# A change to a kernel

A Trainium2 kernel in raw Bass. Each change is traced through the code before it is run; then its result is given, and at the end why.

## The inputs

From the reference program:

~~~python
kernel_name = 'mk_xattn_ffn_d4_seqx_r4_e49ff5'
~~~

The reference program's inputs, by name, type and shape:

~~~text
x: float32 [8, 256, 256]
ctx_2048: float32 [8, 256, 512]
mask_BxS2_if0: int32 [8, 256]
mask_BxS2_fk1: float32 [8, 256]
L0_xattn_W_in: float32 [256, 256]
L0_xattn_b_in: float32 [256]
L0_xattn_g_res: float32 [256]
L0_xattn_g_init: float32 [512]
L0_ffn_g_info: float32 [12, 2, 256]
L0_ffn_W_qkv: float32 [256, 768]
L0_ffn_W_proj: float32 [256, 256]
L0_ffn_b_proj: float32 [256]
L1_xattn_w_qkv: float32 [768, 256]
L1_xattn_w_proj: float32 [256, 256]
L1_xattn_b_proj: float32 [256]
L1_ffn_router_w: float32 [8, 256]
L1_ffn_w1: float32 [256, 3072]
L1_ffn_w2: float32 [3072, 256]
L2_xattn_Wq: float32 [256, 1024]
L2_xattn_Wkv: float32 [512, 2048]
L2_xattn_null_kv: float32 [2, 64]
L2_xattn_Wout: float32 [1024, 256]
L2_xattn_ln_scale: float32 [256]
L2_xattn_ln_bias: float32 [256]
L2_ffn_k0: bool [512, 1024]
L2_ffn_k1: bool [1024, 1024]
L2_ffn_k2: bool [1024, 256]
L2_ffn_s0: float32 []
L2_ffn_s1: float32 []
L2_ffn_s2: float32 []
L3_xattn_W_src: float32 [512, 512]
L3_xattn_b_src: float32 [512]
L3_xattn_W_tgt: float32 [256, 256]
L3_xattn_b_tgt: float32 [256]
L3_xattn_W_out: float32 [256, 512]
L3_xattn_b_out: float32 [256]
L3_ffn_in_proj_w: float32 [768, 256]
L3_ffn_in_proj_b: float32 [768]
L3_ffn_out_proj_w: float32 [256, 256]
L3_ffn_out_proj_b: float32 [256]
L3_ffn_ln1_g: float32 [256]
L3_ffn_ln1_b: float32 [256]
L3_ffn_ln2_g: float32 [256]
L3_ffn_ln2_b: float32 [256]
L3_ffn_wg: float32 [256, 8]
L3_ffn_w1: float32 [8, 256, 1024]
L3_ffn_b1: float32 [8, 1024]
L3_ffn_w2: float32 [8, 1024, 256]
L3_ffn_b2: float32 [8, 256]
~~~

## The kernel

This version passes the check below. Parts that the changes do not touch are left out, as marked.

~~~python
from contextlib import ExitStack
import math
import numpy as np
import concourse.bass as bass
from concourse import mybir
STAGES = 8
F32 = mybir.dt.float32
BF16 = mybir.dt.bfloat16
F32R = mybir.dt.float32r
I32 = mybir.dt.int32
U32 = mybir.dt.uint32
U8 = mybir.dt.uint8
# ... lines 13 to 16 left out
B, N, D = 8, 256, 256
T = B * N
P = 128
KD = D // P
GT = 512
NG = T // GT
DC = 512
KC = DC // P
# ... lines 25 to 63 left out
def feature_rows(w):
    return w.rearrange("(k p) m -> p k m", p=P)
def build(nc, A, out):
    top = ExitStack()
    with top:
        g = Program()
        g.nc, g.A = nc, A
        def sb(name, shape, dt=F32, ctx=top):
            return ctx.enter_context(nc.sbuf_tensor(name, shape, dt))
        g.used = []
        def sem(name):
            s = nc.alloc_semaphore(name=name)
            g.used.append(s)
            return s
        def end_layer(clear):
            if clear:
                nc.clear_and_free_semaphores(g.used)
                nc.all_engine_barrier()
                g.used = []
        g.sb, g.sem = sb, sem
        g.bank = [top.enter_context(nc.psum_tensor(f"bank{i}", [P, 512], F32)) for i in range(8)]
# ... lines 85 to 90 left out
        g.ln_cent = sb("ln_cent", [P, NG, KD, GT])
        g.ln_sq = sb("ln_sq", [P, 2, KD, GT])
# ... lines 93 to 100 left out
        if STAGES >= 1:
            depool_layer(g)
            end_layer(False)
        if STAGES >= 2:
            register_attention_layer(g)
            end_layer(True)
# ... lines 107 to 118 stand in the diff
        if STAGES >= 7:
            masked_attention_layer(g)
            end_layer(False)
        if STAGES >= 8:
            position_attention_layer(g, out)
            end_layer(True)
def hold_pool(g, po):
    return po.tensor_tensor(g.pool_hold[:], g.eps5[:], g.eps6[:], ALU.add)
def start_phase(g):
    nc = g.nc
    loaded = g.sem("start_loaded")
    g.made = made = nc.alloc_semaphore(name="start_made")
    with nc.Block() as block:
        @block.sync
        def _(sp):
            sp.dma_start(g.cst[:], g.A["const"]).then_inc(loaded, 16)
            sp.wait_ge(loaded, 16)
# ... lines 136 to 141 left out
def layer_norm_phase(g, tag, src=None, dst=None, gain=None, shift=None, resid=None, rms_gain=None, eps=None,
                     prefetch=None, prepare=None, by_position=False, loaded=None, aside=None, store=None):
# ... lines 144 to 148 left out
    (mean_ready, mean_copied, mean_spread, centred, squared, var_ready, rooted, inverted, inv_spread, scaled, shifted,
     added, folded, table_set) = (g.sem(f"{tag}_{n}") for n in (
         "mean_ready", "mean_copied", "mean_spread", "centred", "squared", "var_ready", "rooted", "inverted",
         "inverse_spread", "scaled", "shifted", "added", "gain_folded", "root_table"))
    def part(t, gi):
        return t[:, :, gi * GT:(gi + 1) * GT]
    with nc.Block() as block:
        if prefetch is not None or store is not None:
            @block.sync
            def _(sp):
                if prefetch is not None:
                    prefetch(sp)
                if store is not None:
                    stored = g.sem(f"{tag}_stored")
                    for gi in range(NG):
                        sp.wait_ge(added, KD * (gi + 1))
                        sp.dma_start(part(feature_rows(store), gi), part(dst, gi)).then_inc(stored, 16)
# ... lines 166 to 179 left out
        def _(pe):
# ... lines 181 to 195 left out
            def variances(gi):
                pe.wait_ge(squared, gi + 1)
                chunk_sums(g.bank[4 + gi], P, g.ln_sq[:, gi % 2]).then_inc(var_ready, 1)
# ... lines 199 to 203 left out
            if loaded is not None:
                pe.wait_ge(loaded, 16)
# ... lines 206 to 217 left out
        def _(act):
            def square(gi):
# ... lines 220 to 222 left out
                act.activation(g.ln_sq[:, gi % 2], g.ln_cent[:, gi], ACT.Square).then_inc(squared, 1)
# ... lines 224 to 232 left out
            def copy_mean(gi):
                act.wait_ge(mean_ready, gi + 1)
                act.activation(g.ln_mean[:, gi], g.bank[4 + gi][:, 0:P], ACT.Copy).then_inc(mean_copied, 1)
# ... lines 236 to 253 left out
        def _(v):
            def centre(gi):
                v.wait_ge(mean_spread, gi + 1)
                v.tensor_tensor(g.ln_cent[:, gi], part(src, gi),
                                g.bank[gi % 2][:].unsqueeze(1).to_broadcast([P, KD, GT]), ALU.subtract).then_inc(centred, 1)
# ... lines 259 to 289 left out
def depool_layer(g):
    nc, A = g.nc, g.A
    ident, iota, chan = g.c("ident"), g.c("iota"), g.c("chan")
    with ExitStack() as ctx:
        sb = lambda n, s, dt=F32: g.sb("dp_" + n, s, dt, ctx)
# ... lines 295 to 313 left out
        lens_in, x_in, small_in, step, turned, hits, counted = (g.sem("dp_" + n) for n in (
            "lens_loaded", "x_loaded", "weights_loaded", "step", "ends_turned", "hits", "counted"))
        patches_in = [g.sem(f"dp_patches_loaded{gi}") for gi in range(NG)]
        summed = g.sem("dp_squares_summed")
        with nc.Block() as block:
            @block.sync
            def _(sp):
                sp.dma_start(lens[:], A["mask_BxS2_if0"]).then_inc(lens_in, 16)
                sp.dma_start(g.X[:], feature_rows(A["x"])).then_inc(x_in, 16)
                sp.dma_start(gres[:], A["L0_xattn_g_res_col"]).then_inc(small_in, 16)
                sp.dma_start(W[:], feature_rows(A["L0_xattn_W_in"])).then_inc(small_in, 16)
# ... lines 325 to 385 left out
        plugged, lated, aged, decayed, rooted, inverted, scaled, out_ready, added = (g.sem("dq_" + n) for n in (
            "plug_spread", "late", "aged", "decayed", "rooted", "inverted", "patches_scaled", "out_ready", "added"))
        with nc.Block() as block:
# ... lines 389 to 435 left out
            def _(v):
# ... lines 437 to 455 left out
                def add(gi):
                    v.wait_ge(out_ready, gi + 1)
                    for m in range(KD):
                        x = g.X[:, m, gi * GT:(gi + 1) * GT]
# ... lines 460 to 472 left out
                    add(gi)
                v.wait_ge(added, KD * NG)
# ... lines 475 to 481 stand in the diff
    VR = 2 if GA == 4 else 1
    R = VR * len(groups)
    NR = B * R
    per = len(groups[0][0])
    W = per * keys
    KC = 1 if own_keys else keys // P
    NB = per * KC
# ... lines 489 to 493 left out
    sb = lambda n, s, dt=F32: g.sb(f"{tag}_{n}", s, dt, ctx)
# ... lines 495 to 497 left out
    if not divide:
# ... lines 499 to 503 left out
    (scored, maxed, exped, turned, copied_v, copied_a, ready, freed_v, freed_a, valued, inverted, widened, scaled) = (
        g.sem(f"{tag}_{n}") for n in ("scored", "maxed", "exped", "turned", "copied_by_vector", "copied_by_scalar",
                                      "shared_ready", "freed_by_vector", "freed_by_scalar", "valued", "inverted",
                                      "widened", "scaled"))
    ld = [g.sem(f"{tag}_loaded{j}") for j in range(2)] if n_loads else None
    S = [g.bank[u] for u in range(4)]
# ... lines 510 to 512 left out
    exp_table = g.sem(f"{tag}_exp_table")
    SC = 2 if reg is not None else 1
    if divide:
        sums = sb("sums", [P, 2, 4 * per])
        inv = sb("inv", [P, 2, 4 * per])
        divided = g.sem(tag + "_divided")
    if null is not None:
# ... lines 520 to 522 left out
        null_taken = g.sem(tag + "_null_taken")
    if reg is not None:
# ... lines 525 to 532 left out
        reg_made, reg_maxed, reg_inverted = (g.sem(f"{tag}_{n}") for n in ("reg_queries", "reg_maxed", "reg_inverted"))
    def local(h):
        return h % HF
    def unit(n, u):
        r = n % R
        return (r % 2, u, groups[r // 2][u]) if GA == 4 else (u // 2, u % 2, groups[r][u % 2])
# ... lines 539 to 545 stand in the diff
        uses = []
        if not divide and 2 <= n < NR + 2 and (n - 2) % RF == RF - 1:
            uses.append(("spread", (n - 2) // RF))
        if n >= R + 2 and (n - R - 2) % R == 0:
            uses.append(("project", (n - R - 2) // R))
        if null is not None and n >= R + 1 and (n - R - 1) % R == 0:
            uses.append(("null", (n - R - 1) // R))
# ... lines 553 to 559 stand in the diff
        if use[0] == "front":
            return front[use[2]][0]
        if use[0] == "reg":
            return ("a", "v", "v", "v")[use[2]]
        return {"project": "v", "spread": "a", "null": "a", "null_product": "v"}[use[0]]
    ready_at, freed_at, counts = {}, {}, {"v": 0, "a": 0}
    for n, use in enumerate(order):
        ready_at[use] = n + 1
        counts[freer(use)] += 1
        freed_at[use] = counts[freer(use)]
    def wait_freed(eng, use):
# ... lines 571 to 577 stand in the diff
        n = ready_at[use] - 1
        return g.bank[n % 4] if n < len(first) else M
    with nc.Block() as block:
        @block.sync
        def _(sp):
            if n_loads:
                for b in range(B):
                    if b >= 2:
                        if stack is not None:
                            stack.move_queries(sp, b)
                        load_after(sp, b - 2, ready, ready_at, valued, R)
# ... lines 589 to 596 left out
        def _(po):
            def split_keys_and_queries(b):
                wait_freed(po, ("front", b, 0))
# ... lines 600 to 603 left out
                stack.split_keys(po, b, slice(0, N))
                wait_freed(po, ("front", b, 1))
                stack.split_keys(po, b, slice(N, 2 * N))
            for n in range(NR):
                f, r2 = divmod(n, RF)
                if stack is not None and n % R == 0 and n // R + 1 < B:
                    split_keys_and_queries(n // R + 1)
                if null is not None:
                    b, r = divmod(n, R)
                    if r == 0 and b >= 2:
                        po.wait_ge(ready, ready_at[("null", b - 2)])
                    po.wait_ge(divided, 4 * n + 4)
                    po.tensor_copy(pn[:, b % 2, :, 2 * r:2 * r + 2],
                                   prob[:, n % 2, :, keys - 1].rearrange("p (i a) -> p i a", a=2)).then_inc(null_taken, 1)
# ... lines 618 to 623 left out
        def _(pe):
# ... lines 625 to 652 left out
            def turn(n, f):
                fill = FILLS * n + f
                last = f if NB == 4 else 2 * f + 1
                pe.wait_ge(divided if divide else exped, 4 * n + last + 1)
# ... lines 657 to 663 left out
            def values(w):
# ... lines 665 to 686 left out
            def shared(use):
# ... lines 688 to 705 left out
                elif use[0] == "project":
# ... lines 707 to 709 left out
                    if null is not None:
                        wait_freed(pe, ("null", b))
# ... lines 712 to 743 left out
                mm.then_inc(ready, 1)
# ... lines 745 to 774 left out
        def _(act):
# ... lines 776 to 790 left out
            def copy_turned(n, f):
                act.wait_ge(turned, FILLS * n + f + 1)
                o = pT[:, n // 2 % 2, 4 * f:4 * f + 4, n % 2] if GA == 4 else pT[:, n % 2, :, f]
                act.activation(o, TB[f % 2][:].rearrange("p (j q) -> p j q", j=4), ACT.Copy).then_inc(copied_a, 1)
            def shared(use):
# ... lines 796 to 801 left out
                else:
                    act.wait_ge(ready, ready_at[use])
# ... lines 804 to 843 left out
        def _(v):
# ... lines 845 to 890 left out
            def shared(use):
                bank = shared_bank(use)
                if use[0] == "reg" and use[2] == 0:
                    v.wait_ge(ready, ready_at[use])
# ... lines 895 to 897 left out
                v.wait_ge(ready, ready_at[use])
# ... lines 899 to 953 left out
def register_attention_layer(g):
    nc, A = g.nc, g.A
    with ExitStack() as ctx:
        sb = lambda n, s, dt=F32: g.sb("ra_" + n, s, dt, ctx)
# ... lines 958 to 960 left out
        wl, wp = g.sem("rs_weights"), g.sem("ra_weights")
        qm = sb("qm", [P, T], BF16)
        km = sb("km", [P, B, 2, N], BF16)
        with ExitStack() as inner:
# ... lines 965 to 971 left out
            step = g.sem("rs_made")
            def prefetch(sp):
                sp.dma_start(info[:], A["L0_info_col"]).then_inc(wl, 16)
                sp.dma_start(Wqkv[:], feature_rows(A["L0_ffn_W_qkv"])).then_inc(wl, 16)
                sp.dma_start(Wp[:], feature_rows(A["L0_ffn_W_proj"])).then_inc(wp, 16)
# ... lines 977 to 1014 left out
            (q_ready, q_copied, q_squared, gain_ready, gain_made, dots, norms, rooted, inverted, ratio, sim_ready, fin,
             ends_turned, range_ready, rows_made, rows_spread, q_rows) = (g.sem("rs_" + n) for n in (
                "q_ready", "q_copied", "q_squared", "gain_ready", "gain_made", "dots", "norms", "rooted", "inverted",
                "ratio", "sim_ready", "class_step", "ends_turned", "range_ready", "rows_made", "rows_spread", "query_rows"))
            with nc.Block() as block:
# ... lines 1020 to 1063 left out
                def _(act):
# ... lines 1065 to 1072 left out
                    for i in range(4):
                        act.wait_ge(rows_spread, i + 1)
                        act.activation(qm[:, i * GT:(i + 1) * GT], g.bank[i][:], ACT.Copy).then_inc(q_rows, 1)
                @block.vector
                def _(v):
# ... lines 1078 to 1081 left out
                    for n in range(KD * NG):
                        v.wait_ge(q_ready, n + 1)
                        v.tensor_copy(q[:, n % KD, n // KD * GT:(n // KD + 1) * GT], g.bank[n % 4][:]).then_inc(q_copied, 1)
# ... lines 1085 to 1120 left out
        kk = sb("k", [P, 2, KD, N])
# ... lines 1122 to 1124 left out
        made, cleared = g.sem("ra_made"), g.sem("ra_cleared")
# ... lines 1126 to 1134 left out
        front = qkv_front(g, Wqkv, qz, g.c("even16"), lambda b: kk[:, b % 2], lambda b: vz[:, b % 2],
# ... lines 1136 to 1200 left out
class HalfStack:
    def __init__(self, g, sb, keys):
        self.keys = keys
# ... lines 1204 to 1207 left out
        self.queries_split, self.keys_split = g.sem("ca_queries_split"), g.sem("ca_keys_split")
        self.queries_moved = [g.sem(f"ca_queries_moved{j}") for j in range(2)]
        self.keys_moved = [g.sem(f"ca_keys_moved{j}") for j in range(2)]
# ... lines 1211 to 1243 left out
def context_attention_layer(g):
    nc, A = g.nc, g.A
    with ExitStack() as ctx:
        sb = lambda n, s, dt=F32: g.sb("ca_" + n, s, dt, ctx)
# ... lines 1248 to 1251 left out
        kk = sb("k", [P, 2, KD, 2 * N])
        vv = sb("v", [P, 2, 4, 2 * D])
        wl, zeroed = g.sem("ca_weights"), g.sem("ca_zeroed")
        stack = HalfStack(g, sb, kk)
        def prefetch(sp):
            sp.dma_start(Wqkv[:], feature_rows(A["L1_xattn_w_qkv"])).then_inc(wl, 16)
            sp.dma_start(Wp[:], feature_rows(A["L1_xattn_w_proj"])).then_inc(wl, 16)
            sp.dma_start(bias[:], A["L1_xattn_b_proj_col"]).then_inc(wl, 16)
        def prepare(po):
            for j in range(2):
                po.memset(vv[:, j, 2:4], 0.0).then_inc(zeroed, 1)
            po.wait_ge(zeroed, 2)
        layer_norm_phase(g, "n1x", prefetch=prefetch, prepare=prepare)
        def load(sp, b):
            yield sp.dma_start(kk[:, b % 2, :, 0:N], feature_rows(A["ctx"][0:D, b * N:(b + 1) * N]))
            yield sp.dma_start(vv[:, b % 2, 0:2],
                               A["ctx_values"][b * N:(b + 1) * N, :].rearrange("(t p) d -> p t d", p=P))
        def load_after(sp, b, ready, ready_at, valued, R):
# ... lines 1270 to 1272 left out
        front = qkv_front(g, Wqkv, None, None, lambda b: kk[:, b % 2, :, N:2 * N], lambda b: vv[:, b % 2, 2:4])
# ... lines 1274 to 1282 left out
        def take_keys(act, bank, b):
            if b >= 3:
                act.wait_ge(stack.keys_split, 4 * (b - 2))
            return act.activation(kk[:, b % 2, :, N:2 * N], bank[:].rearrange("p (m n) -> p m n", m=KD), ACT.Copy)
        front[0] = ("v", front[0][1], take_queries, False)
        front[1] = ("a", front[1][1], take_keys, False)
# ... lines 1289 to 1293 left out
        def k_of(h, i, b):
            s = 32 * ((h % 8) // 2)
            return kk[s:s + 32, 0, h // 8, :] if b == 0 else stack.k_halves[s:s + 32, b % 2, h // 8, h % 2, :]
        groups = [[[8 * m + 2 * a + odd] for a in range(4)] for m in range(2) for odd in range(2)]
        attention_stream(g, ctx, "ca", 16, 16, groups, 2 * N, front, (0, 4, 6), q_of, k_of,
# ... lines 1299 to 1305 stand in the diff
    first_col = [sum(WIDTHS[:e]) for e in range(E)]
    FC = WIDTH // P
    RW = D + 4
    ident = g.c("ident")
    sent = nc.dram_tensor("rf_sent", (NT * P, RW), F32).ap()
    back = nc.dram_tensor("rf_back", (2 * T + NT * P, D), F32).ap()
    with ExitStack() as ctx:
        sb = lambda n, s, dt=F32: g.sb("rf_" + n, s, dt, ctx)
        W1 = sb("W1", [P, KD, E, WIDTH])
        W2 = sb("W2", [P, E, FC, D])
# ... lines 1316 to 1322 stand in the diff
        again8 = sb("again8", [P, E])
        steps = sb("steps", [P, 16])
# ... lines 1325 to 1331 stand in the diff
        run = sb("run", [P, E, TT])
        m1, m2, best, den = (sb(n, [P, TT]) for n in ("m1", "m2", "best", "den"))
        slotf = sb("slotf", [P, 2, TT])
# ... lines 1335 to 1337 left out
        begun = sb("begun", [P, NT, E])
        tile_expert = sb("tile_expert", [P, NT])
        tile_index = sb("tile_index", [P, NT], I32)
        meta = sb("meta", [P, NT, 4])
        is_first, empty, other, weight, part2, row = (sb(n, [P, NT]) for n in ("is_first", "empty", "other", "weight",
                                                                             "part2", "row"))
        dest = sb("dest", [P, NT], U32)
# ... lines 1345 to 1350 stand in the diff
            return rows[:, 8 * j + 4 * c:8 * j + 4 * c + 4, 0:D]
# ... lines 1352 to 1357 stand in the diff
             "rows_copied", "slots_made", "rows_numbered", "held", "rows_sent", "meta_loaded", "addressed",
             "inputs_turned", "inputs_copied", "hidden", "rectified", "squared", "output", "weighted", "first_weights",
             "second_weights", "returns_added", "returns_turned", "merged"))
        ldx = [g.sem(f"rf_inputs{j}") for j in range(4)]
        out_sent = [g.sem(f"rf_returned{j}") for j in range(3)]
        ldr = [g.sem(f"rf_returns{j}") for j in range(2)]
        def prefetch(sp):
            sp.wait_ge(blank, 1)
# ... lines 1366 to 1380 stand in the diff
            po.memset(again8[:], 1.0).then_inc(made, 1)
            po.tensor_scalar(steps[:], g.c("iota")[:, 0:16], float(P), None, ALU.mult).then_inc(made, 1)
            po.tensor_copy(tiles[:], g.c("iota")[:, 0:NT]).then_inc(made, 1)
            po.tensor_scalar(rows[:, :, D + 3], g.c("token"), 1.0 - T, None, ALU.add).then_inc(numbered, 1)
            for e in range(4):
                po.memset(W1[:, :, e, 256:512], 0.0).then_inc(padded, 1)
                po.memset(W2[:, e, 2:4], 0.0).then_inc(padded, 1)
# ... lines 1388 to 1391 left out
            po.tensor_scalar(spare[:], spare[:], 2.0 * T + 1.0, None, ALU.add).then_inc(made, 1)
            po.wait_ge(made, 9)
        layer_norm_phase(g, "n1f", prefetch=prefetch, prepare=prepare)
# ... lines 1395 to 1400 stand in the diff
                    if i >= 4:
                        sp.wait_ge(tn, i - 3)
                    sp.dma_start(xin[:, i % 4], sent[i * P:(i + 1) * P, 0:D]).then_inc(ldx[i % 4], 16)
                for j in range(3):
                    sp.wait_ge(out_sent[j], 16 * (NT // 3))
                for gi in range(NG):
                    if gi >= 2:
                        sp.wait_ge(ret_turned, gi - 1)
                    for c in range(2):
                        at = c * T + gi * GT
                        sp.dma_start(ret(gi % 2, c), back[at:at + GT, :].rearrange("(t p) d -> p t d", p=P))\
                          .then_inc(ldr[gi % 2], 16)
            @block.gpsimd
            def _(po):
                po.wait_ge(zs, 16 * (NT // 3))
                po.wait_ge(slots_made, 2)
                po.wait_ge(numbered, 4)
                po.wait_ge(row_copied, TT // 2)
                hold_pool(g, po).then_inc(held, 1)
                for c in range(2):
                    for t in range(TT):
                        po.indirect_dma_start(sent, bass.IndirectOffsetOnAxis(ap=slot[:, c, t:t + 1], axis=0), rows[:, t], None)\
                          .then_inc(sent_all, 16)
                po.wait_ge(addressed, 10)
                for i in range(NT):
# ... lines 1426 to 1431 left out
            def _(pe):
                pe.wait_ge(router, 16)
                for k in range(KD):
                    for gi in range(NG):
                        mm = pe.matmul(g.bank[0][32 * gi:32 * gi + 32, :], Wr[:, k], g.XN[:, k, gi * GT:(gi + 1) * GT],
                                       start=(k == 0), stop=(k == KD - 1), skip_group_check=True)
                mm.then_inc(logits, 1)
                for q in range(TT // 2):
                    if q == 2:
                        pe.wait_ge(laid, 1)
                        for j in range(4):
                            mm = pe.transpose(g.bank[3][:, j * P:(j + 1) * P], lgT[:, j * P:(j + 1) * P], ident)
                        mm.then_inc(lg_turned, 1)
                    if q >= 4:
                        pe.wait_ge(row_copied, q - 3)
# ... lines 1447 to 1463 left out
                def hidden(i):
# ... lines 1465 to 1468 left out
                    for c in range(FC):
                        for k in range(KD):
                            mm = pe.matmul(g.bank[2 + i % 2][:, c * P:(c + 1) * P], w1[:, i % 2, k, c * P:(c + 1) * P],
                                           xT[:, i % 2, k], start=(k == 0), stop=(k == KD - 1), skip_group_check=True)
                    mm.then_inc(hp, 1)
                def output(i):
# ... lines 1475 to 1477 left out
                        pe.wait_ge(yc, i - 1)
                    for c in range(FC):
# ... lines 1480 to 1485 stand in the diff
                hidden(0)
                for i in range(NT):
                    if i + 2 < NT:
                        inputs(i + 2)
                    if i + 1 < NT:
# ... lines 1491 to 1499 left out
                                              ret(gi % 2, 0)[:, t, m * P:(m + 1) * P], ident)
                    mm.then_inc(ret_turned, 1)
# ... lines 1502 to 1508 stand in the diff
                        act.activation(prob[:].rearrange("p (g j) e -> p j g e", g=NG),
                                       g.bank[3][:].rearrange("p (j g e) -> p j g e", j=4, g=NG)[:, :, :, 0:E], ACT.Exp,
                                       scale=-1.0).then_inc(taken, 1)
# ... lines 1512 to 1517 stand in the diff
                def copy_weights(i):
                    if i >= 2:
                        act.wait_ge(yp, i - 1)
                    e = act.value_load(tile_index[0:1, i:i + 1], min_val=0, max_val=E - 1)
                    act.activation(w2[:, i % 2].rearrange("p c d -> p (c d)"),
                                   W2[:, ds(e, 1)].rearrange("p o c d -> p (o c d)"), ACT.Copy).then_inc(w2c, 1)
                def copy_inputs(i):
# ... lines 1525 to 1527 left out
                    act.activation(xT[:, i % 2].rearrange("p k n -> p (k n)"), g.bank[i % 2][:, 0:D], ACT.Copy)\
# ... lines 1529 to 1539 left out
                for i in range(NT):
                    if i + 2 < NT:
                        copy_inputs(i + 2)
                    if i + 1 < NT:
                        rectify(i + 1)
                    if i + 2 < NT:
                        copy_weights(i + 2)
            @block.vector
            def _(v):
                spread = lambda t: t[:].unsqueeze(2).to_broadcast([P, TT, E])
                rev = rev8[:].unsqueeze(1).to_broadcast([P, TT, E])
                v.wait_ge(taken, 1)
# ... lines 1552 to 1610 left out
                v.tensor_tensor(begun[:], tiles[:].unsqueeze(2).to_broadcast([P, NT, E]),
                                start8[:].unsqueeze(1).to_broadcast([P, NT, E]), ALU.is_ge).then_inc(st, 1)
# ... lines 1613 to 1628 left out
                v.wait_ge(addressed, 8)
                v.tensor_tensor(weight[:], weight[:], part2[:], ALU.add).then_inc(addressed, 1)
                v.scalar_tensor_tensor(dest[:], row[:], -1.0, empty[:], ALU.add, ALU.add).then_inc(addressed, 1)
# ... lines 1632 to 1637 stand in the diff
                    e = v.value_load(tile_index[0:1, i:i + 1], min_val=0, max_val=E - 1)
                    v.tensor_copy(w1[:, i % 2], W1[:, :, ds(e, 1)].rearrange("p k o w -> p k (o w)")).then_inc(w1c, 1)
                def square(i):
# ... lines 1641 to 1653 left out
                for i in range(NT):
                    if i + 2 < NT:
                        copy_weights(i + 2)
                    if i + 1 < NT:
# ... lines 1658 to 1662 left out
                def merge(gi):
                    v.wait_ge(ret_turned, gi + 1)
                    for m in range(KD):
                        x = g.X[:, m, gi * GT:(gi + 1) * GT]
                        v.tensor_tensor(x, g.bank[2 * (gi % 2) + m][:], x, ALU.add).then_inc(merged, 1)
                add_returns(0)
                for gi in range(NG):
                    if gi + 1 < NG:
# ... lines 1671 to 1677 stand in the diff
    IC = INNER // P
    with ExitStack() as outer:
        gain = g.sb("na_gain", [P, KD], F32, outer)
        shift = g.sb("na_shift", [P, KD], F32, outer)
        with ExitStack() as ctx:
            sb = lambda n, s, dt=F32: g.sb("na_" + n, s, dt, ctx)
            Wq = sb("Wq", [P, KD, INNER])
            Wkv = sb("Wkv", [P, KC, 2 * INNER])
# ... lines 1686 to 1692 stand in the diff
            wl, nkl, placed = g.sem("na_weights"), g.sem("na_null_loaded"), g.sem("na_null_placed")
            def prefetch(sp):
                for half in range(2):
                    sp.dma_start(nk[half * DH:(half + 1) * DH, :], A["L2_null_key"]).then_inc(nkl, 16)
                sp.dma_start(Wq[:], feature_rows(A["L2_xattn_Wq"])).then_inc(wl, 16)
                sp.dma_start(Wkv[:], feature_rows(A["L2_xattn_Wkv"])).then_inc(wl, 16)
                sp.dma_start(Wo[:], feature_rows(A["L2_xattn_Wout"])).then_inc(wl, 16)
                sp.dma_start(nv[:].rearrange("p k h -> p (k h)"), A["L2_null_values"]).then_inc(wl, 16)
                sp.dma_start(gain[:], A["L2_xattn_ln_scale_col"]).then_inc(wl, 16)
                sp.dma_start(shift[:], A["L2_xattn_ln_bias_col"]).then_inc(wl, 16)
            def prepare(po):
                po.wait_ge(nkl, 32)
                for j in range(2):
                    po.tensor_copy(kk[:, j, :, N], nk[:]).then_inc(placed, 1)
                po.wait_ge(placed, 2)
            layer_norm_phase(g, "n2x", prefetch=prefetch, prepare=prepare)
            def load(sp, b):
                yield sp.dma_start(cxT[:, b % 2], feature_rows(A["ctx"][:, b * N:(b + 1) * N]))
            front = []
            for m0 in range(0, IC, 2):
# ... lines 1713 to 1721 left out
                def k_product(pe, bank, b, m0=m0):
                    for m in range(2):
                        for k in range(KC):
                            mm = pe.matmul(bank[:, m * N:(m + 1) * N], Wkv[:, k, (m0 + m) * P:(m0 + m + 1) * P],
                                           cxT[:, b % 2, k], start=(k == 0), stop=(k == KC - 1))
                    return mm
                def k_take(eng, bank, b, m0=m0):
                    return eng.activation(kk[:, b % 2, m0:m0 + 2, 0:N], bank[:].rearrange("p (m n) -> p m n", m=2),
                                          ACT.Copy)
                front += [("v", q_product, q_take, False), ("a", k_product, k_take, True)]
            for t in range(2):
                for half in range(2):
                    def v_product(pe, bank, b, t=t, half=half):
                        for k in range(KC):
                            mm = pe.matmul(bank[:], cxT[:, b % 2, k, t * P:(t + 1) * P],
                                           Wkv[:, k, INNER + half * 512:INNER + (half + 1) * 512],
                                           start=(k == 0), stop=(k == KC - 1))
                        return mm
                    def v_take(eng, bank, b, t=t, half=half):
# ... lines 1741 to 1747 stand in the diff
                             [k * 8 // 12 for k in range(12)],
                             lambda h, i, b: qq[(h % 2) * DH:(h % 2 + 1) * DH, b % 2, h // 2, i * P:(i + 1) * P],
                             lambda h, i, b: kk[(h % 2) * DH:(h % 2 + 1) * DH, b % 2, h // 2, :],
# ... lines 1751 to 1757 stand in the diff
    F1, F2 = 1024, 1024
    C1, C2 = F1 // P, F2 // P
    CT = C1 + C2
    with ExitStack() as ctx:
        sb = lambda n, s, dt=F32: g.sb("sf_" + n, s, dt, ctx)
        W0 = sb("W0", [P, KD, F1], F32R)
        W1 = sb("W1", [P, C1, F2], F32R)
        W2 = sb("W2", [P, C2, D], F32R)
# ... lines 1766 to 1769 left out
        hf = g.ln_sq[:].rearrange("p a k t -> p (a k) t")
        h = sb("h", [P, CT, 2, GT], F32R)
        xs = sb("xs", [P, 2, KD, GT], F32R)
        signs, scales, made = g.sem("sf_signs_loaded"), g.sem("sf_scales_loaded"), g.sem("sf_weights_made")
        def prefetch(sp):
            sp.dma_start(k0[:], feature_rows(A["L2_ffn_k0"])).then_inc(signs, 16)
            sp.dma_start(k1[:], feature_rows(A["L2_ffn_k1"])).then_inc(signs, 16)
            sp.dma_start(k2[:], feature_rows(A["L2_ffn_k2"])).then_inc(signs, 16)
# ... lines 1778 to 1789 left out
        x_hi, x_split, h_ready, relu, h_hi, h_split, y_ready, added, folded, decoded, tripled = (g.sem("sf_" + n) for n in (
            "x_rounded", "x_split", "hidden_ready", "relu", "hidden_rounded", "hidden_split", "output_ready", "added",
            "scale_doubled", "decoded_by_scalar", "decoded_by_pool"))
        def cols(gi):
            return slice(gi * GT, (gi + 1) * GT)
        with nc.Block() as block:
            @block.gpsimd
            def _(po):
                for k in range(1, C1, 2):
                    po.tensor_scalar(W1[:, k], k1[:].bitcast(U8)[:, k], 2.0, -1.0, ALU.mult, ALU.add).then_inc(tripled, 1)
                po.tensor_scalar(W2[:], k2[:].bitcast(U8), 2.0, -1.0, ALU.mult, ALU.add).then_inc(tripled, 1)
            @block.tensor
            def _(pe):
                def first(gi, c):
# ... lines 1804 to 1851 left out
            def _(act):
                act.wait_ge(scales, 48)
                act.activation(sc[:, 0:1], sc[:, 0:1], ACT.Copy, scale=4.0).then_inc(folded, 1)
                act.activation(sc[:, 1:2], sc[:, 1:2], ACT.Copy, scale=2.0).then_inc(folded, 1)
# ... lines 1856 to 1904 left out
def masked_attention_layer(g):
    nc, A = g.nc, g.A
    H, DH = 8, 32
    with ExitStack() as ctx:
        sb = lambda n, s, dt=F32: g.sb("ma_" + n, s, dt, ctx)
        Ws = sb("Ws", [P, KC, 2 * D])
        Wt = sb("Wt", [P, KD, D])
        Wo = sb("Wo", [P, 2 * KD, D])
# ... lines 1913 to 1922 left out
        kk = sb("k", [P, 2, KD, N])
        vv = sb("v", [P, 3, 2, D])
        wl, ml, st, biased = g.sem("ma_weights"), g.sem("mk_loaded"), g.sem("mk_step"), g.sem("ma_values_biased")
        def prefetch(sp):
# ... lines 1927 to 1929 left out
            for t, name in ((Ws, "L3_xattn_W_src"), (Wt, "L3_xattn_W_tgt"), (Wo, "L3_xattn_W_out")):
                sp.dma_start(t[:], feature_rows(A[name])).then_inc(wl, 16)
# ... lines 1932 to 1978 left out
        front = [("v", q_product, q_take, False), ("v", k_product, k_take, True), ("v", v_product, v_take, True)]
        def load_after(sp, b, ready, ready_at, valued, R):
            sp.wait_ge(ready, max(ready_at[("front", b, k)] for k in range(len(front))))
# ... lines 1982 to 1997 left out
def position_attention_layer(g, out):
    nc, A = g.nc, g.A
    H, DH, NP = 4, 64, 16
    with ExitStack() as outer:
# ... lines 2002 to 2004 left out
        with ExitStack() as ctx:
            sb = lambda n, s, dt=F32: g.sb("pa_" + n, s, dt, ctx)
            W = sb("W", [P, KD, 3 * D])
            Wo = sb("Wo", [P, KD, D])
# ... lines 2009 to 2012 left out
            kk = sb("k", [P, 2, KD, N])
# ... lines 2014 to 2016 left out
            wl, made = g.sem("pa_weights"), g.sem("pa_made")
            def prefetch(sp):
                sp.dma_start(W[:], feature_rows(A["L3_ffn_in_proj_w"])).then_inc(wl, 16)
                sp.dma_start(Wo[:], feature_rows(A["L3_ffn_out_proj_w"])).then_inc(wl, 16)
# ... lines 2021 to 2060 left out
            front = [("v", two_chunks(0), take_queries, False), ("a", two_chunks(KD), take_keys, False),
# ... lines 2062 to 2084 left out
def expert_layer(g, out, norm):
    nc, A = g.nc, g.A
    E, FF = 8, 1024
    CAP = T // E
    FC = FF // P
    TT = T // P
    ident = g.c("ident")
    with ExitStack() as outer:
        gain = g.sb("xl_gain", [P, KD], F32, outer)
        shift = g.sb("xl_shift", [P, KD], F32, outer)
        sent = nc.dram_tensor("xl_sent", (2 * T, D), F32).ap()
        back = nc.dram_tensor("xl_back", (T, D), F32).ap()
        with ExitStack() as ctx:
            sb = lambda n, s, dt=F32: g.sb("xl_" + n, s, dt, ctx)
            Wg = sb("Wg", [P, KD, 32])
            lgT = sb("lgT", [P, GT])
# ... lines 2101 to 2103 left out
            zero = sb("zero", [P, 4, D])
# ... lines 2105 to 2117 left out
            w1 = sb("w1", [P, 2, KD, FF])
# ... lines 2119 to 2126 left out
            wl, made, zeroed, zs, held, sent_all, blank = (g.sem("xl_" + n) for n in (
                "weights", "made", "zero_made", "zeroed", "held", "rows_sent", "gate_blank"))
            ldw = [g.sem(f"xe_weights{j}") for j in range(2)]
            ldx = [g.sem(f"xe_rows{j}") for j in range(2)]
            so = [g.sem(f"xe_stored{j}") for j in range(2)]
            got = [g.sem(f"xg_fetched{t}") for t in range(TT)]
            (lp, laid, lg_turned, st, eg, counted, turned, row_copied, tn, xc, hp, hv, yp, yc, gated, gt, merged) = (g.sem("xl_" + n) for n in (
# ... lines 2134 to 2144 left out
            def prefetch(sp):
                sp.wait_ge(blank, 1)
                sp.dma_start(Wg[:, :, 0:E], feature_rows(A["L3_ffn_wg"])).then_inc(wl, 16)
# ... lines 2148 to 2151 left out
                sp.wait_ge(zeroed, 1)
                for n in range(T // (4 * P)):
                    sp.dma_start(sent[n * 4 * P:(n + 1) * 4 * P, :].rearrange("(t p) d -> p t d", p=P), zero[:])\
                      .then_inc(zs, 16)
            def prepare(po):
                po.memset(Wg[:], 0.0).then_inc(blank, 1)
                po.memset(zero[:], 0.0).then_inc(zeroed, 1)
# ... lines 2159 to 2165 left out
            with nc.Block() as block:
# ... lines 2167 to 2180 left out
                def _(po):
                    po.wait_ge(zs, 16 * (T // (4 * P)))
                    po.wait_ge(st, 20)
                    po.wait_ge(row_copied, TT // 2)
# ... lines 2185 to 2197 left out
                def _(pe):
# ... lines 2199 to 2204 left out
                    for q in range(TT // 2):
                        if q == 2:
                            pe.wait_ge(laid, 1)
# ... lines 2208 to 2210 left out
                        if q >= 4:
                            pe.wait_ge(row_copied, q - 3)
# ... lines 2213 to 2222 left out
                    def inputs(e):
                        pe.wait_ge(ldx[e % 2], 16 * (e // 2 + 1))
                        if e == 0:
                            pe.wait_ge(st, 1)
                            pe.wait_ge(row_copied, TT // 2)
# ... lines 2228 to 2269 left out
                def _(act):
                    act.wait_ge(lp, 1)
                    act.activation(lgT[:], g.bank[0][:], ACT.Copy).then_inc(laid, 1)
                    for q in range(TT // 2):
# ... lines 2274 to 2277 left out
                        act.activation(rows[:, 2 * q:2 * q + 2].rearrange("p t d -> p (t d)"), g.bank[4 + q % 4][:], ACT.Copy)\
                           .then_inc(row_copied, 1)
# ... lines 2280 to 2367 left out
def kernel(**inputs):
# ... lines 2369 to 2388 left out
    nv = _np.zeros((P, 8, 16), _np.float32)
# ... lines 2390 to 2402 left out
    A = {k: nc.dram_tensor("in_" + k, v.shape, _mybir.dt.from_np(v.dtype), kind="ExternalInput").ap()
         for k, v in lay.items()}
# ... lines 2405 to 2408 left out
~~~

## The check

Each version is built for the chip and then run in the instruction-level simulator with its race detector on. The run must end, and the outputs must be finite and agree with the reference within bounds. A version can fail by a data race, a semaphore race, a deadlock, NaN or inf, wrong values, a read of memory that it has not written, or a refusal by the build. The simulator fills memory that was never written with NaN and refuses most reads of bytes that still belong to an earlier tile.

## Change 1, to the kernel above

~~~diff
--- before.py
+++ after.py
@@ -107,12 +107,14 @@
         if STAGES >= 3:
             context_attention_layer(g)
             end_layer(False)
-        if STAGES >= 4:
-            routed_ffn_layer(g)
-            end_layer(True)
-        if STAGES >= 5:
-            null_attention_layer(g)
-            end_layer(False)
+        with ExitStack() as keys:
+            na_k = g.sb("na_k", [P, 2, 8, N + 1], F32, keys)
+            if STAGES >= 4:
+                routed_ffn_layer(g, na_k)
+                end_layer(True)
+            if STAGES >= 5:
+                null_attention_layer(g, na_k)
+                end_layer(False)
         if STAGES >= 6:
             sign_ffn_layer(g)
             end_layer(True)
@@ -475,7 +477,7 @@
 def attention_stream(g, ctx, tag, heads, dh, groups, keys, front, front_at, q_of, k_of, v_of, slot_of, project, finish,
                      wl, n_weights, mask=None, own_keys=False, load=None, n_loads=0, load_after=None, null=None, reg=None,
                      stack=None,
-                     divide=False):
+                     divide=False, made=lambda b, k: False):
     nc = g.nc
     ident = g.c("ident")
     GA = len(groups[0])
@@ -539,7 +541,7 @@
     def values_due(n):
         return 2 <= n <= NR + 1 and (n - 2) % VR == VR - 1
     first = [("null_product",)] if null is not None else []
-    first += [("front", 0, k) for k in range(len(front))]
+    first += [("front", 0, k) for k in range(len(front)) if not made(0, k)]
     slots = []
     for n in range(NR + 3):
         b, r = divmod(n, R)
@@ -553,7 +555,7 @@
         if reg is not None and n < NR:
             uses.append(("reg", b, r))
         if b + 1 < B:
-            uses += [("front", b + 1, k) for k in range(len(front)) if front_at[k] == r]
+            uses += [("front", b + 1, k) for k in range(len(front)) if front_at[k] == r and not made(b + 1, k)]
         slots.append([uses[2::3], uses[0::3], uses[1::3]])
     order = first + [use for iteration in slots for slot in iteration for use in slot]
     def freer(use):
@@ -571,7 +573,7 @@
         eng.wait_ge(freed_v if freer(use) == "v" else freed_a, freed_at[use])
     def wait_front(eng, b):
         for who in "va":
-            taken = [("front", b, k) for k in range(len(front)) if front[k][0] == who]
+            taken = [("front", b, k) for k in range(len(front)) if front[k][0] == who and not made(b, k)]
             if taken:
                 wait_freed(eng, max(taken, key=lambda use: freed_at[use]))
     def shared_bank(use):
@@ -1299,7 +1301,7 @@
                          lambda h, c, b: vv[:, b % 2, c, 32 * h:32 * h + 32], pair_slot,
                          project(Wp, KD), add_to_stream(g, bias), wl, 3, load=load, n_loads=2, load_after=load_after,
                          stack=stack)
-def routed_ffn_layer(g):
+def routed_ffn_layer(g, na_k):
     nc, A = g.nc, g.A
     E, WIDTH, NT, TT = 8, 512, 39, T // P
     WIDTHS = [256] * 4 + [512] * 4
@@ -1316,7 +1318,6 @@
         w1 = sb("w1", [P, 2, KD, WIDTH])
         w2 = sb("w2", [P, 2, FC, D])
         Wr = sb("Wr", [P, KD, 32])
-        zero = sb("zero", [P, 3, RW])
         tri = sb("tri", [P, P], BF16)
         rev8 = sb("rev8", [P, E])
         again = sb("again", [P, E, TT])
@@ -1325,7 +1326,9 @@
         tiles = sb("tiles", [P, NT])
         spare = sb("spare", [P, NT])
         rows = sb("rows", [P, TT, RW])
-        lgT = sb("lgT", [P, GT])
+        zero = w1[:, 0].rearrange("p k w -> p (k w)")[:, 0:3 * RW].rearrange("p (t d) -> p t d", t=3)
+        na_Wk = g.ln_cent[:].rearrange("p g k n -> p (g k n)").rearrange("p (k m) -> p k m", k=KC)
+        na_cx = g.ln_sq[:].rearrange("p j k n -> p (j k n)").rearrange("p (b k n) -> p b k n", b=2, k=KC)
         prob, cand, hot1, hot2, loc, take = (sb(n, [P, TT, E]) for n in ("prob", "cand", "hot1", "hot2", "loc", "take"))
         hot = sb("hot", [P, TT, E], BF16)
         tot = sb("tot", [P, E, TT])
@@ -1345,6 +1348,7 @@
         xin = sb("xin", [P, 4, D])
         xT = sb("xT", [P, 2, KD, P])
         r = sb("r", [P, 2, WIDTH])
+        lgT = r[:, 0]
         h = sb("h", [P, 2, WIDTH])
         yt = sb("yt", [P, 3, D])
         def ret(j, c):
@@ -1352,6 +1356,7 @@
         router, blank, made, zeroed, zs, padded = (g.sem("rf_" + n) for n in (
             "router_loaded", "router_blank", "made", "zero_made", "zeros_sent", "weights_padded"))
         wl = g.sem("rf_weights")
+        na_loaded, na_made, na_taken = (g.sem("rf_na_" + n) for n in ("loaded", "keys_made", "keys_taken"))
         (logits, laid, lg_turned, taken, st, counted, turned, row_copied, slots_made, numbered, held, sent_all, meta_in,
          addressed, tn, xc, hp, relu, sq, yp, yc, w1c, w2c, added2, ret_turned, merged) = (g.sem("rf_" + n) for n in (
              "logits", "logits_copied", "logits_turned", "logits_taken", "route_step", "counted", "rows_turned",
@@ -1366,15 +1371,10 @@
             sp.dma_start(Wr[:, :, 0:E], feature_rows(A["L1_ffn_router_w"])).then_inc(router, 16)
             sp.wait_ge(zeroed, 1)
             for n in range(NT // 3):
-                sp.dma_start(sent[n * 3 * P:(n + 1) * 3 * P, :].rearrange("(t p) d -> p t d", p=P), zero[:]).then_inc(zs, 16)
-            for e in range(E):
-                c = slice(first_col[e], first_col[e] + WIDTHS[e])
-                sp.dma_start(W1[:, :, e, 0:WIDTHS[e]], feature_rows(A["L1_ffn_w1"])[:, :, c]).then_inc(wl, 16)
-                k = slice(first_col[e] // P, (first_col[e] + WIDTHS[e]) // P)
-                sp.dma_start(W2[:, e, 0:WIDTHS[e] // P], feature_rows(A["L1_ffn_w2"])[:, k]).then_inc(wl, 16)
+                sp.dma_start(sent[n * 3 * P:(n + 1) * 3 * P, :].rearrange("(t p) d -> p t d", p=P), zero).then_inc(zs, 16)
         def prepare(po):
             po.memset(Wr[:], 0.0).then_inc(blank, 1)
-            po.memset(zero[:], 0.0).then_inc(zeroed, 1)
+            po.memset(w1[:, 0], 0.0).then_inc(zeroed, 1)
             po.tensor_copy(tri[:], g.c("tri")).then_inc(made, 1)
             po.tensor_scalar(rev8[:], g.c("iota8"), -1.0, float(E), ALU.mult, ALU.add).then_inc(made, 1)
             po.memset(again[:], 1.0).then_inc(made, 1)
@@ -1395,6 +1395,14 @@
         with nc.Block() as block:
             @block.sync
             def _(sp):
+                sp.dma_start(na_Wk, feature_rows(A["L2_xattn_Wkv"])[:, :, 0:KC * D]).then_inc(na_loaded, 16)
+                for b in range(2):
+                    sp.dma_start(na_cx[:, b], feature_rows(A["ctx"][:, b * N:(b + 1) * N])).then_inc(na_loaded, 16)
+                for e in range(E):
+                    c = slice(first_col[e], first_col[e] + WIDTHS[e])
+                    sp.dma_start(W1[:, :, e, 0:WIDTHS[e]], feature_rows(A["L1_ffn_w1"])[:, :, c]).then_inc(wl, 16)
+                    k = slice(first_col[e] // P, (first_col[e] + WIDTHS[e]) // P)
+                    sp.dma_start(W2[:, e, 0:WIDTHS[e] // P], feature_rows(A["L1_ffn_w2"])[:, k]).then_inc(wl, 16)
                 sp.wait_ge(sent_all, 16 * 2 * TT)
                 sp.dma_start(meta[:], sent[:, D:RW].rearrange("(t p) d -> p t d", p=P)).then_inc(meta_in, 16)
                 for i in range(NT):
@@ -1480,6 +1488,18 @@
                         mm = pe.matmul(g.bank[4 + i % 2][:, 0:D], h[:, i % 2, c * P:(c + 1) * P], w2[:, i % 2, c],
                                        start=(c == 0), stop=(c == FC - 1))
                     mm.then_inc(yp, 1)
+                pe.wait_ge(na_loaded, 16 * 3)
+                pe.wait_ge(row_copied, TT // 2)
+                for n in range(8):
+                    b, pair = divmod(n, 4)
+                    if n >= 2:
+                        pe.wait_ge(na_taken, n - 1)
+                    for m in range(2):
+                        for k in range(KC):
+                            mm = pe.matmul(g.bank[6 + n % 2][:, m * N:(m + 1) * N],
+                                           na_Wk[:, k, (2 * pair + m) * P:(2 * pair + m + 1) * P], na_cx[:, b, k],
+                                           start=(k == 0), stop=(k == KC - 1))
+                    mm.then_inc(na_made, 1)
                 pe.wait_ge(slots_made, 2)
                 inputs(0)
                 inputs(1)
@@ -1502,7 +1522,7 @@
             @block.scalar
             def _(act):
                 act.wait_ge(logits, 1)
-                act.activation(lgT[:], g.bank[0][:], ACT.Copy).then_inc(laid, 1)
+                act.activation(lgT, g.bank[0][:], ACT.Copy).then_inc(laid, 1)
                 for q in range(TT // 2):
                     if q == 2:
                         act.wait_ge(lg_turned, 1)
@@ -1512,6 +1532,11 @@
                     act.wait_ge(turned, q + 1)
                     act.activation(rows[:, 2 * q:2 * q + 2, 0:D], g.bank[4 + q % 4][:].rearrange("p (t d) -> p t d", t=2),
                                    ACT.Copy).then_inc(row_copied, 1)
+                for n in range(8):
+                    b, pair = divmod(n, 4)
+                    act.wait_ge(na_made, n + 1)
+                    act.activation(na_k[:, b, 2 * pair:2 * pair + 2, 0:N],
+                                   g.bank[6 + n % 2][:].rearrange("p (m n) -> p m n", m=2), ACT.Copy).then_inc(na_taken, 1)
                 act.wait_ge(wl, 16 * 2 * E)
                 act.wait_ge(padded, 8)
                 act.wait_ge(addressed, 1)
@@ -1632,6 +1657,7 @@
                 v.wait_ge(addressed, 10)
                 v.wait_ge(wl, 16 * 2 * E)
                 v.wait_ge(padded, 8)
+                v.wait_ge(zs, 16 * (NT // 3))
                 def copy_weights(i):
                     if i >= 2:
                         v.wait_ge(hp, i - 1)
@@ -1671,7 +1697,7 @@
                         add_returns(gi + 1)
                     merge(gi)
                 v.wait_ge(merged, KD * NG)
-def null_attention_layer(g):
+def null_attention_layer(g, kk):
     nc, A = g.nc, g.A
     H, DH = 16, 64
     INNER = H * DH
@@ -1686,7 +1712,6 @@
             Wo = sb("Wo", [P, IC, D])
             cxT = sb("cxT", [P, 2, KC, N])
             qq = sb("q", [P, 2, IC, N])
-            kk = sb("k", [P, 2, IC, N + 1])
             vv = sb("v", [P, 2, 2, INNER])
             nv = sb("nv", [P, IC, H])
             nk = sb("nk", [P, IC])
@@ -1741,7 +1766,7 @@
                         return eng.tensor_copy(vv[:, b % 2, t, half * 512:(half + 1) * 512], bank[:])
                     front.append(("v", v_product, v_take, True))
             def load_after(sp, b, ready, ready_at, valued, R):
-                sp.wait_ge(ready, max(ready_at[("front", b, k)] for k in range(len(front))))
+                sp.wait_ge(ready, ready_at[("front", b, len(front) - 1)])
             def finish(v, bank, b):
                 return v.tensor_copy(g.XN[:, :, b * N:(b + 1) * N], bank[:].rearrange("p (m n) -> p m n", m=KD))
             attention_stream(g, ctx, "na", H, DH, [[[2 * r], [2 * r + 1]] for r in range(H // 2)], N + 1, front,
@@ -1751,7 +1776,7 @@
                              lambda h, c, b: vv[:, b % 2, c, h * DH:(h + 1) * DH],
                              lambda h: ((h % 4) // 2, (h % 2) * DH, DH, True, True),
                              project(Wo, IC), finish, wl, 6, load=load, n_loads=1, load_after=load_after,
-                             null={"values": nv, "out": Wo}, divide=True)
+                             null={"values": nv, "out": Wo}, divide=True, made=lambda b, k: b < 2 and k in (1, 3, 5, 7))
         layer_norm_phase(g, "nax", src=g.XN, dst=g.X, gain=gain, shift=shift, resid=g.X, eps=g.eps6)
 def sign_ffn_layer(g):
     nc, A = g.nc, g.A
~~~

### Trace

1. Hunks in order.
 - Driver: `na_k` [128,2,8,257] F32 is allocated around layers 4 and 5.
 - `attention_stream`: new `made` predicate filters `first`, `uses` and `wait_front`.
 - `routed_ffn_layer`: takes `na_k`; tiles `zero` and `lgT` go.
 - Views: `zero` over `w1[:, 0]`, `na_Wk` over `g.ln_cent`, `na_cx` over `g.ln_sq`, `lgT` over `r[:, 0]`.
 - Three semaphores `rf_na_*`.
 - `prefetch` loses the W1/W2 loads; the zero DMA uses the view, and its memset fills `w1[:, 0]`.
 - Sync queue of the main block: three na loads, then the W1/W2 loads.
 - PE: 8 key products into banks 6 and 7. Scalar: 8 evacuations into `na_k`. Vector: a wait on `zs`.
 - Null layer: `kk` is the argument, `load_after` waits on one use, `made` covers k in (1,3,5,7) for b<2.

2. View sizes. `ln_cent` holds 4*2*512 = 4096 elements; `na_Wk` with KC=4 gives m=1024, and the load takes columns 0:`KC * D` = 1024 = INNER, the key half of Wkv. `ln_sq` holds 2*2*512 = 2048; `na_cx` is 2*4*256 = 2048. `w1[:, 0]` holds 2*512 = 1024 and `zero` takes 3*260 = 780, with d=260=RW. `r[:, 0]` is [128,512], as `lgT` was. All are F32, and every regrouping is contiguous. This step closes.

3. Is the zero source stable? Pool does `po.memset(w1[:, 0], 0.0).then_inc(zeroed, 1)`; sync waits `zeroed` 1 and issues NT//3 = 13 DMAs, adding 16 each to `zs`. The next writer of `w1[:, 0]` is Vector's `copy_weights(0)`. Could it write while a DMA still reads? The new `v.wait_ge(zs, 16 * (NT // 3))` requires 208, the full total, before it. The Trainium skill says of a DMA semaphore that only the full increment means the data has landed; 208 is full for all thirteen. The view is covered.

4. Does `lgT` on `r[:, 0]` meet `rectify`? Scalar writes it before `laid`; PE waits `laid` and transposes four blocks, raising `lg_turned`, which Scalar awaits at q=2. The rectified results come only after the row loop and the key loop on that queue. All 128 partitions are written, since logits fill 32*gi+32 rows for gi 0..3 from a 32-column `Wr`. No overlap remains.

5. W1/W2 loads moved from the layer-norm block to the main block. Readers: Scalar and Vector wait `wl` at 16*2*8 = 256; 8 experts times 2 DMAs gives 256. Pool's padding touches columns 256:512 and chunks 2:4 of experts 0..3, while the loads take 0:256 and 0:2 there. Only the timing changes.

6. Do the na loads overwrite layer-norm data in use? They are issued in the following `nc.Block()`, after phase "n1f" and its block have closed. The printed main block names neither `ln_cent` nor `ln_sq` otherwise. The next layer norm, "n2x", is in a later block after `end_layer(True)`'s barrier. PE waits `na_loaded` 48 = 3*16, with no other user of that semaphore. The suspicion finds nothing.

7. Key products, run by hand. n=0: bank 6, b=0, pair 0; m=0 runs k=0..3 into columns 0:256 and finishes, m=1 into 256:512. The second start flag clears the bank's written bits, but the first group has no later matmul, so its data stays. n=2 waits `na_taken` 1, so n=0 is evacuated. n=5: bank 7, b=1, pair 1, waits 4, so n=3 in bank 7 is out. n=7: waits 6, so n=5 is out. Scalar waits `na_made` n+1 and writes `na_k[:, b, 2*pair:2*pair+2, 0:256]`. Column 256 remains for the null key.

8. Are banks 6 and 7 free? Row transposes use `g.bank[4 + q % 4]`, q 0..7, evacuated by Scalar; the new `pe.wait_ge(row_copied, TT // 2)` needs all 8. The experts use banks 0..5, the merge 0..3. The bank of the counting matmul is in the left-out lines; nothing printed puts it in 6 or 7.

9. Can the queues lock? Sync begins with unconditioned loads, so `na_loaded` reaches 48. PE sits before `slots_made`; Scalar has by then finished its row loop and serves `na_made` in turn. Vector's routing depends on `taken`, raised earlier in Scalar's queue. Pool's scatter needs `slots_made`, `numbered`, `row_copied` and `zs`, none behind the key products. No cycle appears.

10. Null layer. `front` alternates q,k for m0=0,2,4,6, so keys are 1,3,5,7, and 8..11 are values. Key use 3 writes chunks 2,3 from Wkv chunks 2,3, the same as pair 1 above. `first` becomes null_product, 0,2,4,6,8,9,10,11: 9 uses, banks n%4. The last four, indices 5..8, occupy banks 1,2,3,0 and are all freed by Vector, and `wait_front` takes the maximum over Vector's fronts. For b<2 Scalar's list is empty and `if taken:` skips it; the keys were finished before the barrier.

11. Do lookups of missing keys remain? `load_after` now reads `("front", b, 11)`, which always exists. front_at = 0,0,1,2,2,3,4,4,5,6,6,7: use 11 alone has r=7, so it is later than every other use of that b, including the b>=2 keys, and `cxT` is free. At b=2 keys return through `k_take`, whose reuse guard lies in unprinted lines that the filter does not alter. Other printed lookups of ("front", b, 0) and ("front", b, 1) are under `stack`, absent here.

12. Null column: `prepare` copies `nk` into `kk[:, j, :, N]` for both j before the stream, so all 257 columns are written. `na_k` outlives both layers through the `keys` stack.

13. Space: the routed layer gains 16448 bytes and loses 3120 + 2048, net 11280 per partition. The global constants are not all printed, so the total cannot be formed. The three semaphores join `g.used` and are cleared once after the layer.

14. Weighing: no fault was followed to an end. The riskiest new access is Vector's overwrite of the zero source, closed by `v.wait_ge(zs, 16 * (NT // 3))`; next is the reuse of banks 6 and 7, closed by the `row_copied` and `na_taken` waits. Residual doubt is space and the unprinted shared-bank code. The forecast is a pass.

Verdict before the run: it passes the check (chance of passing: 78 in 100).

### Result

The version passed the check. It also gave the right result on a Trainium2 chip.

## Why change 1 passed

A near version failed with a data race:

~~~text
PsumBankConflict: PSUM bank conflict (core 0): PE WRITE(bank6) and the earlier Activation READ(bank6) both use PSUM bank 6, partitions 0-31, and nothing orders them: the earlier instruction is Activation instruction #846 and engine PE is only synchronized with Activation instructions through #843.
Prior Instruction I-11320 : ACT Activation wait:S[rf_rows_turned]>=7 out=[dt.float32@rf_rows_set+3120:[[4160, 128], [260, 2], [1, 256]]] in=[dt.float32@bank6_set:[[512, 128], [1, 512]], 0, 1, 0] func=ActivationFunctionType.Copy  update:S[rf_rows_copied]++1
[cut]
~~~

From that version to this one:

~~~diff
--- before.py
+++ after.py
@@ -1490,4 +1490,5 @@
                     mm.then_inc(yp, 1)
                 pe.wait_ge(na_loaded, 16 * 3)
+                pe.wait_ge(row_copied, TT // 2)
                 for n in range(8):
                     b, pair = divmod(n, 4)
~~~

The riskiest place is the first two key products. They write banks 6 and 7, which the row transposes have just used through `g.bank[4 + q % 4]`: bank 6 at q = 2 and 6, bank 7 at q = 3 and 7.

The loop's own guard starts late. `pe.wait_ge(na_taken, n - 1)` applies only from n = 2, so n = 0 and n = 1 need another order. Inside the row loop PE waits `row_copied` only to q - 3, which at q = 7 is 4: copies q = 0..3.

The near version's message shows this. The earlier access is Scalar's `I-11320`, which waits `rf_rows_turned` >= 7, so it is q = 6 and reads bank 6. PE is ordered only through #843, and #846 is three copies later, which fits q = 3 and q = 6.

The one line that differs, `pe.wait_ge(row_copied, TT // 2)`, raises the wait to 8, all the copies, before n = 0. From n = 2 on, `na_taken` frees each bank.

The deciding rule is that two engines' accesses to one PSUM bank and quadrant must be ordered. It comes from the message, and the PSUM skill page agrees.

The trace in hindsight. The forecast was right. Step 8 decided it: it names the bank reuse and the `row_copied` wait that closes it, and step 7 adds the `na_taken` waits.

Recounted: 13 * 16 = 208, 16 * 2 * 8 = 256, 3 * 16 = 48, the net 11280 bytes, and nine uses in `first`. All stand.

Step 8 rested on left-out lines for the counting matmul's bank, step 11 for the reuse guard of `kk`, and step 13 on an unformed space total. The pass settles the space and shows no fault from the other two in the simulator; the chip run gave the right result.

To carry over. When new matmuls borrow PSUM banks that an earlier loop on the same engine used, check that the first trips wait for the last evacuation of each bank; a reuse wait that starts at the third trip does not cover them.
